# Gated FFN tail: which engine rounds the last hidden products, and the vector engine's order over the final blocks

A Trainium2 kernel in raw Bass, reviewed for correctness before it was run.

## The reference

~~~python
import numpy as np
import jax
import jax.numpy as jnp
def _softmax(x, axis=-1):
    return jax.nn.softmax(x, axis=axis)
def _gelu(x):
    return jax.nn.gelu(x, approximate=True)
def _silu(x):
    return jax.nn.silu(x)
def _sigmoid(x):
    return jax.nn.sigmoid(x)
def _layernorm(x, axis=-1, eps=1e-05):
    m = jnp.mean(x, axis=axis, keepdims=True)
    v = jnp.var(x, axis=axis, keepdims=True)
    return (x - m) / jnp.sqrt(v + eps)
def _scatter_add(tgt, idx, src, axis=0):
    return tgt.at[idx].add(src)
def _segment_sum(src, seg, n):
    return jax.ops.segment_sum(src, seg, n)
kernel_name = 'mk_xattn_ffn_d1_seqx_r8_947bfa'
def setup_inputs(seed: int=0):
    np.random.seed(seed)
    _w = jnp.asarray
    def _rec_inputs():
        import jax
        import jax.numpy as jnp
        _rk = jax.random.key(seed)
        x = -0.0005207 + 1.001 * jax.random.normal(jax.random.fold_in(_rk, 1), (16, 64, 128), jnp.float32)
        _lenS = 64 - jax.random.randint(jax.random.fold_in(_rk, 7), (16,), 0, max(1, 64 // 4) + 1, jnp.int32)
        _lenS2 = 64 - jax.random.randint(jax.random.fold_in(_rk, 8), (16,), 0, max(1, 64 // 4) + 1, jnp.int32)
        _ctx_512P = jax.random.normal(jax.random.fold_in(_rk, 11), (16, 16, 64), jnp.float32)
        _ctx_512c = jax.random.dirichlet(jax.random.fold_in(_rk, 511), 0.3 * jnp.ones((16,), jnp.float32), (16, 64))
        _ctx_512t = jnp.einsum('bsk,bkd->bsd', _ctx_512c, _ctx_512P)
        _ctx_512t = _ctx_512t * jax.lax.rsqrt(jnp.mean(jnp.square(_ctx_512t)) + 1e-12) * 0.953939
        ctx_512 = 0.502058 + 0.29099 * (_ctx_512t + 0.3 * jax.random.normal(jax.random.fold_in(_rk, 611), (16, 64, 64), jnp.float32))
        itok_BxS2xS_0_7 = jax.random.randint(jax.random.fold_in(_rk, 12), (16, 64, 64), 0, 8, jnp.int32)
        return (x, ctx_512, itok_BxS2xS_0_7)
    x, ctx_512, itok_BxS2xS_0_7 = _rec_inputs()
    def _L0_xattn_setup():
        import jax, jax.numpy as jnp
        import numpy as np
        key = jax.random.key(seed)
        k1, k2, k3, k4, k5 = jax.random.split(key, 5)
        B, K, S, E, I, D = (4, 2, 64, 8, 128, 256)
        x = jax.random.normal(k1, (B, S, I), dtype=jnp.float32)
        weights = jax.random.uniform(k2, (B, K, S), dtype=jnp.float32)
        ensembles = jax.random.randint(k3, (B, K, S), 0, E, dtype=jnp.int64)
        lim1 = float(np.sqrt(6.0 / (D + I)))
        proj_in = jax.random.uniform(k4, (E, D, I), dtype=jnp.float32, minval=-lim1, maxval=lim1)
        proj_out = jax.random.uniform(k5, (E, I, D), dtype=jnp.float32, minval=-lim1, maxval=lim1)
        return {'x': x, 'weights': weights, 'ensembles': ensembles, 'proj_in': proj_in, 'proj_out': proj_out}
    _L0_xattn_all = _L0_xattn_setup()
    _L0_xattn_in = {k: v for k, v in _L0_xattn_all.items() if k in ('proj_in', 'proj_out')}
    del _L0_xattn_all
    def _L0_ffn_setup():
        import jax, jax.numpy as jnp
        import numpy as np
        DIM = 128
        HIDDEN = 384
        SCALE = 1.0 / 127.0
        def _dequant(w_int, dtype):
            return w_int.astype(dtype) * jnp.asarray(SCALE, dtype)
        key = jax.random.key(seed)
        k_x, k_g, k_u, k_d = jax.random.split(key, 4)
        x = jax.random.normal(k_x, (4, 256, DIM), dtype=jnp.float32)
        w_gate = jax.random.randint(k_g, (HIDDEN, DIM), -127, 128, dtype=jnp.int32)
        w_up = jax.random.randint(k_u, (HIDDEN, DIM), -127, 128, dtype=jnp.int32)
        w_down = jax.random.randint(k_d, (DIM, HIDDEN), -127, 128, dtype=jnp.int32)
        return {'x': x, 'w_gate': w_gate, 'w_up': w_up, 'w_down': w_down}
    _L0_ffn_all = _L0_ffn_setup()
    _L0_ffn_in = {k: v for k, v in _L0_ffn_all.items() if k in ('w_gate', 'w_up', 'w_down')}
    del _L0_ffn_all
    return {'x': x, 'ctx_512': ctx_512, 'itok_BxS2xS_0_7': itok_BxS2xS_0_7, 'L0_xattn_proj_in': _L0_xattn_in['proj_in'], 'L0_xattn_proj_out': _L0_xattn_in['proj_out'], 'L0_ffn_w_gate': _L0_ffn_in['w_gate'], 'L0_ffn_w_up': _L0_ffn_in['w_up'], 'L0_ffn_w_down': _L0_ffn_in['w_down']}
def reference(x, ctx_512, itok_BxS2xS_0_7, L0_xattn_proj_in, L0_xattn_proj_out, L0_ffn_w_gate, L0_ffn_w_up, L0_ffn_w_down):
    import jax
    import jax.numpy as jnp
    def _L0_xattn_ref(x, weights, ensembles, proj_in, proj_out):
        import jax, jax.numpy as jnp
        import numpy as np
        E = proj_in.shape[0]
        h = jax.nn.relu(jnp.einsum('edi,bsi->bsed', proj_in, x))
        o = jnp.einsum('eid,bsed->bsei', proj_out, h)
        onehot = jax.nn.one_hot(ensembles, E, dtype=x.dtype)
        gate = jnp.einsum('bks,bkse->bse', weights, onehot)
        return jnp.einsum('bsei,bse->bsi', o, gate)
    def _L0_ffn_ref(x, w_gate, w_up, w_down):
        import jax, jax.numpy as jnp
        import numpy as np
        DIM = 128
        HIDDEN = 384
        SCALE = 1.0 / 127.0
        def _dequant(w_int, dtype):
            return w_int.astype(dtype) * jnp.asarray(SCALE, dtype)
        wg = _dequant(w_gate, x.dtype)
        wu = _dequant(w_up, x.dtype)
        wd = _dequant(w_down, x.dtype)
        gate = jnp.einsum('bsd,hd->bsh', x, wg)
        up = jnp.einsum('bsd,hd->bsh', x, wu)
        h = jax.nn.silu(gate) * up
        return jnp.einsum('bsh,dh->bsd', h, wd)
    x = x + _L0_xattn_ref(_layernorm(x, axis=-1), ctx_512, itok_BxS2xS_0_7, L0_xattn_proj_in, L0_xattn_proj_out)
    x = x + _L0_ffn_ref(_layernorm(x, axis=-1), L0_ffn_w_gate, L0_ffn_w_up, L0_ffn_w_down)
    return x
_drawn_inputs = setup_inputs
def setup_inputs(seed=0):
    import zlib
    import numpy as np
    out = dict(_drawn_inputs(seed))
    spreads = {}
    factors = {}
    for name, (base, spread) in spreads.items():
        noise = np.random.default_rng([zlib.crc32(name.encode()), seed]).standard_normal(out[name].shape)
        drawn = base * np.exp(spread * noise) if base else spread * noise
        out[name] = jnp.asarray(drawn.astype(out[name].dtype))
    for name, factor in factors.items():
        out[name] = (out[name] * factor).astype(out[name].dtype)
    return out
~~~

## The kernel before

This version passed the check below.

~~~python
import concourse.bass as bass
from concourse import mybir
from contextlib import ExitStack
def xattn_ffn_program(
    nc: bass.Bass,
    x_tok: bass.AP,
    x_feat: bass.AP,
    ctx_kt: bass.AP,
    ids_kt: bass.AP,
    w_experts: bass.AP,
    w_ffn: bass.AP,
    out_feat: bass.AP,
):
    f32 = mybir.dt.float32
    f32r = mybir.dt.float32r
    i32 = mybir.dt.int32
    ALU = mybir.AluOpType
    ACT = mybir.ActivationFunctionType
    P = 128
    E = w_experts.shape[1]
    T = x_feat.shape[1]
    N = 512
    Q = N // 2
    HALVES = T // N
    TILES = T // P
    TPH = N // P
    STEPS = HALVES * E
    CH = w_experts.shape[2] // 2 // P
    M = STEPS * CH
    HR = 4
    LAG = 3
    SPARE = (M - CH) % HR
    PR = 6
    MR = 3
    FC = w_ffn.shape[1] // 3 // P
    QUARTERS = T // Q
    K = QUARTERS * FC
    HI_BY_DVE = (K - 1,)
    BY_POOL = (0, 1, 2, 3, 4, 5, 7, 9)
    GROUPS = [range(0, 2), range(2, TPH), range(TPH, TILES), range(TILES, TILES + TPH),
              range(TILES + TPH, TILES + TPH + 2), range(TILES + TPH + 2, 2 * TILES)]
    BEHIND = 3
    OTHER_BANK = (1, 5)
    BY_DVE = [2, 2, 0, 0, 0, 0]
    ROUTING_AT = 5
    WARM = 9
    EPS = 1e-5
    SCALE = 1.0 / 127.0
    with ExitStack() as ctx:
        def sb(name, shape, dt=f32):
            return ctx.enter_context(nc.sbuf_tensor(name, shape, dt))
        def bank(name):
            return ctx.enter_context(nc.psum_tensor(name, [P, N], f32))
        def sem(name):
            return ctx.enter_context(nc.semaphore(name))
        xt = sb("xt", [P, TILES, P])
        acc = sb("acc", [P, T])
        cw = sb("cw", [P, T])
        ids = sb("ids", [P, T], i32)
        we = sb("we", [P, E, 2 * CH * P])
        wf = sb("wf", [P, 3 * FC * P], i32)
        ident = sb("ident", [P, P])
        ones = sb("ones", [P, P], f32r)
        zero = sb("zero", [P, N], f32r)
        neg_half = sb("neg_half", [P, TPH])
        table = sb("table", [P, 1])
        stats = sb("stats", [P, 2 * TILES, 6])
        mv = sb("mv", [P, 2 * TILES, 2])
        veps = sb("veps", [P, 2 * TILES])
        rstd = sb("rstd", [P, 2 * TILES])
        shift = sb("shift", [P, 2 * TILES])
        xn = sb("xn", [P, 2 * TILES, P])
        nh = sb("nh", [P, 2 * T], f32r)
        nl = sb("nl", [P, 2 * T], f32r)
        weh = sb("weh", [P, E, 2 * CH * P], f32r)
        wel = sb("wel", [P, E, 2 * CH * P], f32r)
        wff = sb("wff", [P, 3 * FC * P])
        wfh = sb("wfh", [P, 3 * FC * P], f32r)
        wfl = sb("wfl", [P, 3 * FC * P], f32r)
        chl = sb("chl", [P, T], f32r)
        msk = sb("msk", [P, MR, N], f32r)
        gbc = sb("gbc", [P, 2, N])
        gated = sb("gated", [P, 2, N])
        hh = sb("hh", [P, HR, N], f32r)
        hl = sb("hl", [P, HR, N], f32r)
        sg = sb("sg", [P, HR, Q])
        prod = sb("prod", [P, PR, Q])
        fh = sb("fh", [P, K, Q], f32r)
        fl = sb("fl", [P, K, Q], f32r)
        res = sb("res", [P, T])
        hid = [bank(f"hid{i}") for i in range(HR)]
        outp = [bank(f"outp{i}") for i in range(2)]
        gate_ps = bank("gate_ps")
        tr_ps = bank("tr_ps")
        x0_in = [sem(f"x0_in{i}") for i in range(2)]
        x1_in = sem("x1_in")
        cw_in = [sem(f"cw_in{h}") for h in range(HALVES)]
        ids_in = [sem(f"ids_in{h}") for h in range(HALVES)]
        we_in = [sem(f"we_in{e}") for e in range(E)]
        wf_in = sem("wf_in")
        acc_in = sem("acc_in")
        zero_ready = sem("zero_ready")
        zeroed = sem("zeroed")
        ones_ready = sem("ones_ready")
        ident_ready = sem("ident_ready")
        stats_ready = sem("stats_ready")
        aggr_ready = sem("aggr_ready")
        veps_ready = sem("veps_ready")
        rstd_ready = sem("rstd_ready")
        shift_ready = sem("shift_ready")
        y_turned = sem("y_turned")
        n_turned = sem("n_turned")
        norm_ready = sem("norm_ready")
        norm_act_ready = sem("norm_act_ready")
        nh_ready = sem("nh_ready")
        nl_ready = sem("nl_ready")
        w_float = sem("w_float")
        w_hi = sem("w_hi")
        w_lo = sem("w_lo")
        chi_ready = sem("chi_ready")
        chl_ready = sem("chl_ready")
        mask_ready = sem("mask_ready")
        gate_done = sem("gate_done")
        gbc_ready = sem("gbc_ready")
        hid_done = sem("hid_done")
        hh_ready = sem("hh_ready")
        hl_ready = sem("hl_ready")
        out_done = sem("out_done")
        gated_ready = sem("gated_ready")
        acc_done = sem("acc_done")
        acc_last = sem("acc_last")
        up_done = sem("up_done")
        sg_ready = sem("sg_ready")
        prod_ready = sem("prod_ready")
        fh_ready = sem("fh_ready")
        fl_pool_ready = sem("fl_pool_ready")
        fl_ready = sem("fl_ready")
        down_done = sem("down_done")
        sum_scaled = sem("sum_scaled")
        res_ready = sem("res_ready")
        res_last = sem("res_last")
        stored = sem("stored")
        block = ctx.enter_context(nc.Block())
        def half(t, h):
            return t[:, h * N:(h + 1) * N]
        def quarter(t, q):
            return t[:, q * Q:(q + 1) * Q]
        def group_cols(g):
            return slice(GROUPS[g].start * P, GROUPS[g].stop * P)
        def group_bank(g):
            return gate_ps if g in OTHER_BANK else tr_ps
        def step_sum(n, c=slice(0, N)):
            return hid[SPARE][:, 0:Q] if (n == STEPS - 1 and c.start > 0) else outp[n % 2][:, c]
        def turned_tile(g, i):
            b = i - GROUPS[g].start
            return group_bank(g)[:, b * P:(b + 1) * P]
        def ffn_block(b):
            return slice(b * FC * P, (b + 1) * FC * P)
        def lo_taken(engine, k):
            by_pool = sum(1 for j in BY_POOL if j <= k)
            if k in BY_POOL:
                engine.wait_ge(fl_pool_ready, by_pool)
            else:
                engine.wait_ge(fl_ready, k + 1 - by_pool)
        @block.sync
        def _(sp):
            def load_weights_of_choices(h):
                sp.dma_start(half(cw, h), half(ctx_kt, h)).then_inc(cw_in[h], 16)
            def load_choices(h):
                sp.dma_start(half(ids, h), half(ids_kt, h)).then_inc(ids_in[h], 16)
            def load_expert(e):
                sp.dma_start(we[:, e, :], w_experts[:, e, :]).then_inc(we_in[e], 16)
            for i in range(2):
                sp.dma_start(xt[:, 2 * i:2 * i + 2, :], x_tok[:, 2 * i:2 * i + 2, :]).then_inc(x0_in[i], 16)
            load_expert(0)
            load_expert(1)
            load_weights_of_choices(0)
            load_expert(2)
            load_choices(0)
            sp.dma_start(xt[:, TPH:TILES, :], x_tok[:, TPH:TILES, :]).then_inc(x1_in, 16)
            load_expert(3)
            sp.dma_start(acc[:, :], x_feat).then_inc(acc_in, 16)
            for e in range(4, E):
                load_expert(e)
            load_weights_of_choices(1)
            load_choices(1)
            sp.dma_start(wf[:, :], w_ffn).then_inc(wf_in, 16)
            for q in range(QUARTERS):
                if q < QUARTERS - 1:
                    sp.wait_ge(res_ready, q + 1)
                else:
                    sp.wait_ge(res_last, 1)
                sp.dma_start(quarter(out_feat, q), quarter(res, q)).then_inc(stored, 16)
            sp.wait_ge(stored, 16 * QUARTERS)
        @block.gpsimd
        def _(pool):
            def lo_expert(e):
                pool.wait_ge(w_hi, e + 1)
                for parts in ((0, 1), (1, 2)) if e < 2 else ((0, 2),):
                    c = slice(parts[0] * CH * P, parts[1] * CH * P)
                    nc.gpsimd.tensor_tensor(wel[:, e, c], we[:, e, c], weh[:, e, c].bitcast(f32),
                                            ALU.subtract).then_inc(w_lo, parts[1] - parts[0])
            def lo_routing(h):
                pool.wait_ge(acc_done, ROUTING_AT + 1)
                pool.wait_ge(chi_ready, h + 1)
                low = half(chl, h)[P // 2:P, :]
                nc.gpsimd.tensor_tensor(low, half(cw, h)[P // 2:P, :], low.bitcast(f32),
                                        ALU.subtract).then_inc(chl_ready, 1)
            def lo_ffn(b):
                pool.wait_ge(w_float, b + 1)
                pool.wait_ge(w_hi, E + b + 1)
                c = ffn_block(b)
                nc.gpsimd.tensor_tensor(wfl[:, c], wff[:, c], wfh[:, c].bitcast(f32),
                                        ALU.subtract).then_inc(w_lo, 1)
            def reciprocal_root(g):
                pool.wait_ge(veps_ready, g + 1)
                r = slice(GROUPS[g].start, GROUPS[g].stop)
                nc.gpsimd.tensor_tensor(rstd[:, r], veps[:, r], neg_half[:, 0:len(GROUPS[g])],
                                        ALU.pow).then_inc(rstd_ready, 1)
            def accumulate(n, c=slice(0, N)):
                if n == 0:
                    pool.wait_ge(acc_in, 16)
                else:
                    pool.wait_ge(acc_done, n)
                if n == ROUTING_AT + 1:
                    pool.wait_ge(chl_ready, HALVES)
                pool.wait_ge(gated_ready, n + 1)
                a = half(acc, n // E)[:, c]
                nc.gpsimd.tensor_tensor(a, a, gated[:, n % 2, c], ALU.add).then_inc(acc_done, 1)
            def lo_prod(k):
                pool.wait_ge(fh_ready, k + 1)
                nc.gpsimd.tensor_tensor(fl[:, k, :], prod[:, k % PR, :], fh[:, k, :].bitcast(f32),
                                        ALU.subtract).then_inc(fl_pool_ready, 1)
            def add_rest(q):
                pool.wait_ge(sum_scaled, q + 1)
                nc.gpsimd.tensor_tensor(quarter(res, q), quarter(res, q), quarter(acc, q),
                                        ALU.add).then_inc(res_ready, 1)
            nc.gpsimd.memset(zero[:, :].bitcast(f32), 0.0).then_inc(zero_ready, 1)
            nc.gpsimd.memset(ident[:, :], 0.0).then_inc(zeroed, 1)
            nc.gpsimd.memset(neg_half[:, :], -0.5).then_inc(zeroed, 1)
            nc.gpsimd.memset(ones[:, :].bitcast(f32), 1.0).then_inc(ones_ready, 1)
            pool.wait_ge(zeroed, 2)
            nc.gpsimd.affine_select(out=ident[:, :], in_=ident[:, :], compare_op=ALU.not_equal, fill=1.0,
                                    base=0, pattern=[[-1, P]], channel_multiplier=1).then_inc(ident_ready, 1)
            reciprocal_root(0)
            reciprocal_root(1)
            for e in range(3):
                lo_expert(e)
            for n in range(STEPS - 1):
                if n == 0:
                    lo_expert(3)
                    lo_expert(4)
                    reciprocal_root(2)
                elif n + 4 < E:
                    lo_expert(n + 4)
                if E + 3 <= n < E + 6:
                    lo_ffn(n - E - 3)
                accumulate(n, slice(0, N) if n < STEPS - 2 else slice(Q, N))
                if n == ROUTING_AT:
                    lo_routing(1)
                if n == E:
                    reciprocal_root(3)
            pool.wait_ge(gated_ready, STEPS + 1)
            accumulate(STEPS - 1, slice(Q, N))
            for k in BY_POOL:
                if k in (0, 1):
                    reciprocal_root(4 + k)
                lo_prod(k)
                if k in (7, 9):
                    add_rest((k - 7) // 2)
            add_rest(2)
        @block.scalar
        def _(act):
            def hi_expert(e):
                act.wait_ge(we_in[e], 16)
                nc.scalar.activation(weh[:, e, :], we[:, e, :], ACT.Copy).then_inc(w_hi, 1)
            def float_ffn(b):
                act.wait_ge(wf_in, 16)
                c = ffn_block(b)
                nc.scalar.activation(wff[:, c], wf[:, c], ACT.Copy).then_inc(w_float, 1)
            def hi_ffn(b):
                act.wait_ge(wf_in, 16)
                c = ffn_block(b)
                nc.scalar.activation(wfh[:, c], wf[:, c], ACT.Copy).then_inc(w_hi, 1)
            def hi_routing(h):
                act.wait_ge(cw_in[h], 16)
                nc.scalar.activation(half(chl, h), half(cw, h), ACT.Copy).then_inc(chi_ready, 1)
            def normalise(g, j):
                act.wait_ge(shift_ready, g + 1)
                act.wait_ge(rstd_ready, g + 1)
                i = GROUPS[g][j]
                src = xt[:, i, :] if i < TILES else turned_tile(g, i)
                nc.scalar.activation(xn[:, i, :], src, ACT.Identity, bias=shift[:, i:i + 1],
                                     scale=rstd[:, i:i + 1]).then_inc(norm_act_ready, 1)
            def hi_norm(g):
                act.wait_ge(n_turned, g + 1)
                c = group_cols(g)
                nc.scalar.activation(nh[:, c], group_bank(g)[:, 0:c.stop - c.start],
                                     ACT.Copy).then_inc(nh_ready, 1)
            def gate_copy(n):
                act.wait_ge(gate_done, n + 1)
                if n >= 2:
                    act.wait_ge(gated_ready, n - 1)
                nc.scalar.activation(gbc[:, n % 2, :], gate_ps[:, :], ACT.Copy).then_inc(gbc_ready, 1)
            def hi_hidden(m):
                act.wait_ge(hid_done, m + 1)
                if m >= HR:
                    act.wait_ge(out_done, m - HR + 1)
                nc.scalar.activation(hh[:, m % HR, :], hid[m % HR][:, :], ACT.Relu).then_inc(hh_ready, 1)
            def silu(k):
                act.wait_ge(up_done, k + 1)
                if k >= HR:
                    act.wait_ge(prod_ready, k - HR + 1)
                nc.scalar.activation(sg[:, k % HR, :], hid[k % HR][:, 0:Q], ACT.Silu,
                                     scale=SCALE).then_inc(sg_ready, 1)
            def hi_prod(k):
                act.wait_ge(prod_ready, k + 1)
                nc.scalar.activation(fh[:, k, :], prod[:, k % PR, :], ACT.Copy).then_inc(fh_ready, 1)
            def scale_sum(q):
                act.wait_ge(down_done, FC * (q + 1))
                nc.scalar.activation(quarter(res, q), outp[q % 2][:, 0:Q], ACT.Copy,
                                     scale=SCALE * SCALE).then_inc(sum_scaled, 1)
            act.wait_ge(ones_ready, 1)
            nc.scalar.activation(table[:, :], ones[:, 0:1].bitcast(f32), ACT.Silu)
            hi_expert(0)
            hi_expert(1)
            hi_norm(0)
            hi_norm(1)
            hi_expert(2)
            for m in range(M):
                n = m // CH
                if m == 13:
                    hi_norm(2)
                if m == 30:
                    hi_norm(3)
                hi_hidden(m)
                if 8 <= m < 8 + TPH:
                    normalise(2, m - 8)
                if 25 <= m < 25 + TPH:
                    normalise(3, m - 25)
                if m % CH:
                    if n >= 1:
                        gate_copy(n - 1)
                    if E - 1 <= n < E + 2:
                        float_ffn(n + 1 - E)
                    if n == 0:
                        hi_expert(3)
                else:
                    if 1 <= n and n + 3 < E:
                        hi_expert(n + 3)
                    if n == ROUTING_AT:
                        hi_routing(1)
                    if E <= n < E + 3:
                        hi_ffn(n - E)
            gate_copy(STEPS - 1)
            silu(0)
            silu(1)
            hi_prod(0)
            silu(2)
            hi_prod(1)
            normalise(4, 0)
            normalise(4, 1)
            silu(3)
            hi_prod(2)
            hi_norm(4)
            normalise(5, 0)
            normalise(5, 1)
            silu(4)
            hi_prod(3)
            hi_norm(5)
            silu(5)
            hi_prod(4)
            for k in range(6, K):
                silu(k)
                if k - 1 not in HI_BY_DVE:
                    hi_prod(k - 1)
                if k in (8, 10):
                    scale_sum((k - 8) // 2)
            scale_sum(2)
        @block.vector
        def _(dve):
            def layernorm_stats(g, part=None):
                if g >= BEHIND:
                    dve.wait_ge(y_turned, g - BEHIND + 1)
                else:
                    dve.wait_ge((*x0_in, x1_in)[g], 16)
                tiles = GROUPS[g] if part is None else GROUPS[g][2 * part:2 * part + 2]
                for i in tiles:
                    src = xt[:, i, :] if i < TILES else turned_tile(g, i)
                    nc.vector.bn_stats(stats[:, i, :], src).then_inc(stats_ready, 1)
                for i in tiles:
                    dve.wait_ge(stats_ready, i + 1)
                    nc.vector.bn_aggr(mv[:, i, :], stats[:, i, :]).then_inc(aggr_ready, 1)
                if part == 0:
                    return
                dve.wait_ge(aggr_ready, GROUPS[g].stop)
                r = slice(GROUPS[g].start, GROUPS[g].stop)
                nc.vector.tensor_scalar(veps[:, r], mv[:, r, 1], EPS, None, ALU.add).then_inc(veps_ready, 1)
            def normalise(g):
                dve.wait_ge(rstd_ready, g + 1)
                r = slice(GROUPS[g].start, GROUPS[g].stop)
                nc.vector.scalar_tensor_tensor(out=shift[:, r], in0=mv[:, r, 0], scalar=-1.0, in1=rstd[:, r],
                                               op0=ALU.mult, op1=ALU.mult).then_inc(shift_ready, 1)
                for i in GROUPS[g][:BY_DVE[g]]:
                    src = xt[:, i, :] if i < TILES else turned_tile(g, i)
                    nc.vector.tensor_scalar(xn[:, i, :], src, mv[:, i, 0:1], rstd[:, i:i + 1],
                                            ALU.subtract, ALU.mult).then_inc(norm_ready, 1)
            def lo_norm(g):
                dve.wait_ge(nh_ready, g + 1)
                c = group_cols(g)
                nc.vector.tensor_tensor(nl[:, c], group_bank(g)[:, 0:c.stop - c.start], nh[:, c].bitcast(f32),
                                        ALU.subtract).then_inc(nl_ready, 1)
            def split_routing(h):
                dve.wait_ge(cw_in[h], 16)
                nc.vector.tensor_copy(half(chl, h), half(cw, h)).then_inc(chi_ready, 1)
                dve.wait_ge(chi_ready, h + 1)
                low = half(chl, h)[P // 2:P, :]
                nc.vector.tensor_tensor(low, half(cw, h)[P // 2:P, :], low.bitcast(f32),
                                        ALU.subtract).then_inc(chl_ready, 1)
            def mask(n):
                h = n // E
                if n % E == 0:
                    dve.wait_ge(ids_in[h], 16)
                    dve.wait_ge(chl_ready, h + 1)
                if n >= MR:
                    dve.wait_ge(gate_done, n - MR + 1)
                nc.vector.scalar_tensor_tensor(out=msk[:, n % MR, :], in0=half(ids, h), scalar=float(n % E),
                                               in1=half(chl, h).bitcast(f32),
                                               op0=ALU.is_equal, op1=ALU.mult).then_inc(mask_ready, 1)
            def lo_hidden(m):
                dve.wait_ge(hh_ready, m + 1)
                nc.vector.scalar_tensor_tensor(out=hl[:, m % HR, :], in0=hid[m % HR][:, :], scalar=0.0,
                                               in1=hh[:, m % HR, :].bitcast(f32),
                                               op0=ALU.max, op1=ALU.subtract).then_inc(hl_ready, 1)
            def apply_gate(n, c=slice(0, N)):
                dve.wait_ge(out_done, CH * (n + 1) - (1 if n == STEPS - 1 and c.start == 0 else 0))
                dve.wait_ge(gbc_ready, n + 1)
                if n >= 2:
                    dve.wait_ge(acc_done, n - 1)
                nc.vector.tensor_tensor(gated[:, n % 2, c], step_sum(n, c), gbc[:, n % 2, c],
                                        ALU.mult).then_inc(gated_ready, 1)
            def accumulate(n, c):
                a = half(acc, n // E)[:, c]
                nc.vector.tensor_tensor(a, a, gated[:, n % 2, c], ALU.add).then_inc(acc_last, 1)
            def multiply(k):
                dve.wait_ge(sg_ready, k + 1)
                if k >= PR:
                    lo_taken(dve, k - PR)
                nc.vector.tensor_tensor(prod[:, k % PR, :], hid[k % HR][:, Q:N], sg[:, k % HR, :],
                                        ALU.mult).then_inc(prod_ready, 1)
            def lo_prod(k):
                if k in HI_BY_DVE:
                    dve.wait_ge(prod_ready, k + 1)
                    nc.vector.tensor_copy(fh[:, k, :], prod[:, k % PR, :]).then_inc(fh_ready, 1)
                dve.wait_ge(fh_ready, k + 1)
                nc.vector.tensor_tensor(fl[:, k, :], prod[:, k % PR, :], fh[:, k, :].bitcast(f32),
                                        ALU.subtract).then_inc(fl_ready, 1)
            def finish(q):
                dve.wait_ge(down_done, FC * (q + 1))
                nc.vector.scalar_tensor_tensor(out=quarter(res, q), in0=outp[q % 2][:, 0:Q],
                                               scalar=SCALE * SCALE, in1=quarter(acc, q),
                                               op0=ALU.mult, op1=ALU.add).then_inc(res_last, 1)
            left, right = slice(0, Q), slice(Q, N)
            layernorm_stats(0)
            layernorm_stats(1)
            normalise(0)
            normalise(1)
            lo_norm(0)
            lo_norm(1)
            split_routing(0)
            for m in range(M):
                if m in (4, 5):
                    layernorm_stats(2, m - 4)
                if m == 7:
                    normalise(2)
                if m == 14:
                    lo_norm(2)
                if m in (22, 23):
                    layernorm_stats(3, m - 22)
                if m == 25:
                    normalise(3)
                lo_hidden(m)
                if m == 0:
                    mask(0)
                if m % CH:
                    if m < M - 1:
                        mask(m // CH + 1)
                elif m > LAG:
                    apply_gate((m - LAG) // CH)
            lo_norm(3)
            apply_gate(STEPS - 2)
            dve.wait_ge(acc_done, STEPS - 2)
            dve.wait_ge(gated_ready, STEPS - 1)
            accumulate(STEPS - 2, left)
            apply_gate(STEPS - 1, left)
            apply_gate(STEPS - 1, right)
            dve.wait_ge(acc_last, 1)
            dve.wait_ge(gated_ready, STEPS)
            accumulate(STEPS - 1, left)
            multiply(0)
            layernorm_stats(4)
            multiply(1)
            layernorm_stats(5)
            normalise(4)
            multiply(2)
            normalise(5)
            multiply(3)
            lo_norm(4)
            multiply(4)
            lo_norm(5)
            multiply(5)
            multiply(6)
            for k in range(7, K):
                multiply(k)
                if k - 1 not in BY_POOL:
                    lo_prod(k - 1)
            lo_prod(K - 1)
            finish(QUARTERS - 1)
        @block.tensor
        def _(pe):
            def warm_up():
                pe.wait_ge(zero_ready, 1)
                for _ in range(WARM):
                    nc.tensor.matmul(outp[1][:, :], zero[:, 0:P], zero[:, :], start=True, stop=True)
            def turn_norm(g):
                if g == 0:
                    pe.wait_ge(ident_ready, 1)
                elif g == 2:
                    pe.wait_ge(nl_ready, 1)
                if BY_DVE[g]:
                    pe.wait_ge(norm_ready, sum(BY_DVE[:g + 1]))
                if BY_DVE[g] < len(GROUPS[g]):
                    pe.wait_ge(norm_act_ready, GROUPS[g].stop - sum(BY_DVE[:g + 1]))
                for i in GROUPS[g]:
                    last = nc.tensor.transpose(turned_tile(g, i), xn[:, i, :], ident[:, :])
                last.then_inc(n_turned, 1)
            def turn_y(g):
                if g in OTHER_BANK:
                    pe.wait_ge(gbc_ready, STEPS)
                else:
                    pe.wait_ge(nl_ready, g)
                if g == BEHIND:
                    pe.wait_ge(acc_done, E)
                else:
                    pe.wait_ge(acc_last, CH)
                    if g > BEHIND + 1:
                        pe.wait_ge(acc_done, STEPS)
                for i in GROUPS[g]:
                    c = (i - TILES) * P
                    last = nc.tensor.transpose(turned_tile(g, i), acc[:, c:c + P], ident[:, :])
                last.then_inc(y_turned, 1)
            def gate(n):
                if n == 0:
                    pe.wait_ge(ones_ready, 1)
                    pe.wait_ge(nl_ready, 2)
                else:
                    pe.wait_ge(gbc_ready, n)
                pe.wait_ge(mask_ready, n + 1)
                nc.tensor.matmul(gate_ps[:, :], ones[:, :], msk[:, n % MR, :],
                                 start=True, stop=True).then_inc(gate_done, 1)
            def by_hi(dst, wh, wl, xh, start=True):
                nc.tensor.matmul(dst, wh, xh, start=start, stop=False)
                nc.tensor.matmul(dst, wl, xh, start=False, stop=False)
            def by_lo(dst, wh, xl, stop=True):
                return nc.tensor.matmul(dst, wh, xl, start=False, stop=stop)
            def first_products_by_quarters():
                pe.wait_ge(w_lo, 1)
                for q in range(2):
                    pe.wait_ge(nh_ready, q + 1)
                    for m in range(CH):
                        w = slice(m * P, (m + 1) * P)
                        by_hi(quarter(hid[m], q), weh[:, 0, w], wel[:, 0, w], quarter(nh, q))
                        if m == 0:
                            pe.wait_ge(nl_ready, q + 1)
                        last = by_lo(quarter(hid[m], q), weh[:, 0, w], quarter(nl, q))
                        if q == 1:
                            last.then_inc(hid_done, 1)
            def first_product(m):
                n, c = m // CH, m % CH
                h, e = n // E, n % E
                if c == 0 and h == 0:
                    pe.wait_ge(w_lo, 2 * e + 1)
                if c == 0 and e == 0:
                    pe.wait_ge(nh_ready, BEHIND)
                if m >= HR:
                    pe.wait_ge(hl_ready, m - HR + 1)
                w = slice(c * P, (c + 1) * P)
                by_hi(hid[m % HR][:, :], weh[:, e, w], wel[:, e, w], half(nh, h))
                if c == 0 and e == 0:
                    pe.wait_ge(nl_ready, BEHIND)
                by_lo(hid[m % HR][:, :], weh[:, e, w], half(nl, h)).then_inc(hid_done, 1)
            def second_product(m):
                n, c = m // CH, m % CH
                e = n % E
                if c == 0 and n < E:
                    pe.wait_ge(w_lo, 2 * e + 2)
                if c == 0 and n >= 2:
                    pe.wait_ge(gated_ready, n - 1)
                pe.wait_ge(hh_ready, m + 1)
                w = slice((CH + c) * P, (CH + c + 1) * P)
                by_hi(outp[n % 2][:, :], weh[:, e, w], wel[:, e, w], hh[:, m % HR, :], start=(c == 0))
                pe.wait_ge(hl_ready, m + 1)
                by_lo(outp[n % 2][:, :], weh[:, e, w], hl[:, m % HR, :],
                      stop=(c == CH - 1)).then_inc(out_done, 1)
            def last_products_by_quarters():
                n = STEPS - 1
                pe.wait_ge(gated_ready, n - 1)
                for q in range(2):
                    dst = step_sum(n, slice(q * Q, (q + 1) * Q))
                    for m in range(n * CH, M):
                        c = m % CH
                        w = slice((CH + c) * P, (CH + c + 1) * P)
                        xh, xl = (quarter(t[:, m % HR, :], q) for t in (hh, hl))
                        if q == 0:
                            pe.wait_ge(hh_ready, m + 1)
                        by_hi(dst, weh[:, E - 1, w], wel[:, E - 1, w], xh, start=(c == 0))
                        if q == 0:
                            pe.wait_ge(hl_ready, m + 1)
                        last = by_lo(dst, weh[:, E - 1, w], xl, stop=(c == CH - 1))
                        if q == 0 and c == 0:
                            gate(n)
                    last.then_inc(out_done, 1)
            def gate_up(k):
                q, c = k // FC, k % FC
                if k == 0:
                    pe.wait_ge(w_lo, 2 * E + 3)
                if k < HR:
                    pe.wait_ge(hl_ready, M - HR + k + 1)
                    if k == SPARE:
                        pe.wait_ge(gated_ready, STEPS + 1)
                else:
                    pe.wait_ge(prod_ready, k - HR + 1)
                xh, xl = (quarter(t, QUARTERS + q) for t in (nh, nl))
                blocks = [(quarter(hid[k % HR], b), slice((b * FC + c) * P, (b * FC + c + 1) * P))
                          for b in range(2)]
                if c == 0:
                    pe.wait_ge(nh_ready, BEHIND + max(1, q))
                for b, (dst, w) in enumerate(blocks):
                    by_hi(dst, wfh[:, w], wfl[:, w], xh)
                    if c == 0 and b == 0:
                        pe.wait_ge(nl_ready, BEHIND + max(1, q))
                    last = by_lo(dst, wfh[:, w], xl)
                last.then_inc(up_done, 1)
            def down(k):
                q, c = k // FC, k % FC
                if c == 0:
                    if q == 0:
                        pe.wait_ge(gated_ready, STEPS - 1)
                    elif q == 1:
                        pe.wait_ge(gated_ready, STEPS + 1)
                    else:
                        pe.wait_ge(sum_scaled, q - 1)
                w = slice((2 * FC + c) * P, (2 * FC + c + 1) * P)
                dst = outp[q % 2][:, 0:Q]
                pe.wait_ge(fh_ready, k + 1)
                by_hi(dst, wfh[:, w], wfl[:, w], fh[:, k, :], start=(c == 0))
                lo_taken(pe, k)
                by_lo(dst, wfh[:, w], fl[:, k, :], stop=(c == FC - 1)).then_inc(down_done, 1)
            warm_up()
            turn_norm(0)
            turn_norm(1)
            first_products_by_quarters()
            for m in range(CH, M + LAG - CH):
                if m == 13:
                    turn_norm(2)
                if m == 22:
                    turn_y(3)
                if m == 30:
                    turn_norm(3)
                if m < M:
                    first_product(m)
                if m >= LAG:
                    second_product(m - LAG)
                if m % CH and m > CH and m < M:
                    gate(m // CH - 1)
            last_products_by_quarters()
            gate_up(0)
            gate_up(1)
            turn_y(4)
            gate_up(2)
            turn_y(5)
            gate_up(3)
            gate_up(4)
            gate_up(5)
            down(0)
            turn_norm(4)
            down(1)
            gate_up(6)
            turn_norm(5)
            down(2)
            for k in range(7, K):
                gate_up(k)
                down(k - 4)
            for k in range(K - 4, K):
                down(k)
def kernel(x, ctx_512, itok_BxS2xS_0_7, L0_xattn_proj_in, L0_xattn_proj_out,
           L0_ffn_w_gate, L0_ffn_w_up, L0_ffn_w_down):
    import numpy as np
    import concourse.bacc as bacc
    from concourse import mybir
    from concourse.bass_utils import run_bass_kernel_spmd
    P = 128
    x = np.asarray(x)
    B, S, D = x.shape
    T = B * S
    win, wout = np.asarray(L0_xattn_proj_in), np.asarray(L0_xattn_proj_out)
    E, HID, _ = win.shape
    CH = HID // P
    rows = x.reshape(T, D)
    w_experts = np.concatenate(
        [win.transpose(2, 0, 1), wout.reshape(E, D, CH, P).transpose(3, 0, 2, 1).reshape(P, E, CH * D)], axis=2)
    down = np.asarray(L0_ffn_w_down).T
    w_ffn = np.concatenate(
        [np.asarray(L0_ffn_w_gate).T, np.asarray(L0_ffn_w_up).T,
         down.reshape(-1, P, D).transpose(1, 0, 2).reshape(P, -1)], axis=1)
    def choices_first(a):
        a = np.asarray(a).transpose(1, 0, 2).reshape(-1, T)
        return np.concatenate([a, a], axis=0)
    arrays = {
        "x_tok": rows.reshape(T // P, P, D).transpose(1, 0, 2),
        "x_feat": rows.T,
        "ctx_kt": choices_first(ctx_512),
        "ids_kt": choices_first(itok_BxS2xS_0_7),
        "w_experts": w_experts,
        "w_ffn": w_ffn,
    }
    arrays = {k: np.ascontiguousarray(v) for k, v in arrays.items()}
    nc = bacc.Bacc("TRN2", target_bir_lowering=False, num_devices=1)
    ins = [nc.dram_tensor(k, v.shape, mybir.dt.from_np(v.dtype), kind="ExternalInput").ap()
           for k, v in arrays.items()]
    out = nc.dram_tensor("out_feat", (D, T), mybir.dt.float32, kind="ExternalOutput").ap()
    xattn_ffn_program(nc, *ins, out)
    r = run_bass_kernel_spmd(nc, [arrays], core_ids=[0])
    return np.ascontiguousarray(r.results[0]["out_feat"].T).reshape(B, S, D)
~~~

## The change

The FFN splits each product `prod` into a rounded high part `fh` and a remainder `fl`, so that the down projection can run as three float32r matmuls. The change hands the rounding of block K-2 to the vector engine, which already does it for block K-1, and so takes one copy off the scalar engine near the end of the kernel. The vector engine now finishes both parts of block K-2 before it multiplies block K-1. This lets `down(K - 2)` start earlier and shortens the tail.

~~~diff
--- before.py
+++ after.py
@@ -34,9 +34,9 @@
     MR = 3
     FC = w_ffn.shape[1] // 3 // P
     QUARTERS = T // Q
     K = QUARTERS * FC
-    HI_BY_DVE = (K - 1,)
+    HI_BY_DVE = (K - 2, K - 1)
     BY_POOL = (0, 1, 2, 3, 4, 5, 7, 9)
     GROUPS = [range(0, 2), range(2, TPH), range(TPH, TILES), range(TILES, TILES + TPH),
               range(TILES + TPH, TILES + TPH + 2), range(TILES + TPH + 2, 2 * TILES)]
     BEHIND = 3
@@ -509,12 +509,14 @@
             multiply(4)
             lo_norm(5)
             multiply(5)
             multiply(6)
-            for k in range(7, K):
+            for k in range(7, K - 1):
                 multiply(k)
                 if k - 1 not in BY_POOL:
                     lo_prod(k - 1)
+            lo_prod(K - 2)
+            multiply(K - 1)
             lo_prod(K - 1)
             finish(QUARTERS - 1)
         @block.tensor
         def _(pe):
~~~

## The check

The check is the build for the chip, then a run in the instruction-level simulator with its race detector on. The run must end, and the outputs must be finite and agree with the reference within bounds. The ways it can end:

A. it passes
B. a data race: two accesses to the same memory (SBUF, PSUM or DRAM) that nothing orders, a PSUM bank conflict among them
C. a semaphore race: a wait that different increments can meet, or an increment or clear that is not ordered with a wait and can change what the wait sees
D. deadlock or hang: instructions wait on each other for ever, whether the build finds the cycle, the simulator stops, or the run times out
E. NaN or inf turns up in an output or on the way
F. wrong values: finite, but they differ from the reference by more than the check allows
G. a read of memory that was never written or still holds another tile's data, or an access out of bounds
H. the build refuses the kernel: no space, an operand or instruction that the hardware rules do not allow, or a check of the builder such as low-precision accumulation
I. the chip stops the program with an error

## The review, before the run

Sizes: T=1024, Q=256, FC=3, QUARTERS=4, so K=12. `HI_BY_DVE` is now (10, 11). `BY_POOL` leaves blocks 6, 8, 10 and 11 to the vector engine.

**Vector order after the change.** multiply 7, lo 6, multiply 8, multiply 9, lo 8, multiply 10, lo 10, multiply 11, lo 11, `finish(3)`. Each block is multiplied once, and each non-pool block is split once.

**Scalar order.** silu 8, hi 7, sum 0, silu 9, hi 8, silu 10, hi 9, sum 1, silu 11, sum 2. `hi_prod(10)` is skipped, so `fh_ready` gets 10 increments from scalar and 2 from vector. The total of 12 matches `down(11)`.

**`fh_ready`, the least trusted place.** Its waits are positional: `wait_ge(fh_ready, k + 1)` is taken to mean that blocks 0..k are written. That holds only if the increments come in block order.
- Before the change, vector's sole increment (block 11) followed `lo_prod(10)`, which waited for `fh_ready` ≥ 11. All eleven scalar increments therefore came first.
- Now the copy of block 10 waits only on `dve.wait_ge(prod_ready, k + 1)`, which is 11 and is vector's own count. The wait for `fh_ready` ≥ 11 comes after that copy's increment, too late to order it.
- Vector's latest earlier wait on this semaphore is 9, in `lo_prod(8)`. `multiply(10)` waits for `sg_ready` ≥ 11, which is `silu(10)`. On scalar, `hi_prod(9)` comes after `silu(10)`.
- The other wait in `multiply(10)` is `lo_taken(dve, 4)`, meaning `fl_pool_ready` ≥ 5, and it says nothing about block 9. On the PE, `gate_up(10)` follows `down(5)`, which also does not involve it.
- Scalar's tenth increment and vector's block-10 increment are therefore unordered, and either can take the count from 9 to 10.
- Two waits want 10 to mean that `fh[:, 9, :]` is written: pool's `lo_prod(9)` and the PE's `down(9)`. Either could be released by vector's copy of block 10 while scalar is still writing block 9.

With `multiply(11)` first, its wait for `sg_ready` ≥ 12 would have put `silu(11)`, and with it the earlier `hi_prod(9)`, ahead of the copy. The reorder removes that protection.

**Likely timing.** By the Trainium skill's "ScalarE: Activation LUTs", a 256-column activation with immediates costs about 186 + 213 ≈ 400 ns. Vector must run a PSUM multiply of similar length and then the copy. Scalar probably increments first, so the values may well come out right. That is timing and not order, and a race detector should still object. The code elsewhere keeps one semaphore per engine (`fl_pool_ready`/`fl_ready`, `res_ready`/`res_last`) or orders the engines by a wait (`accumulate` waits on `gated_ready` before `lo_routing`).

**Checked and safe.**
- Deadlock: `silu(11)` and `gate_up(11)` need `prod_ready` ≥ 8, and `lo_prod(10)` needs nothing from block 11. No cycle.
- `fl_ready`: the order 6, 8, 10, 11 gives 1 to 4; `lo_taken` asks for 2, 3 and 4 at blocks 8, 10 and 11.
- `prod` slots: block 10 uses slot 4 and block 11 uses slot 5; `multiply(11)` waits for `fl_pool_ready` ≥ 6, and no later block overwrites either slot.
- `sg[3]` and `hid[3]` for block 11: `silu(11)` and `gate_up(11)` wait for `multiply(7)`; `multiply(11)` waits for `silu(11)`.
- Output banks: `down(9)` waits for `sum_scaled` ≥ 2 before it restarts `outp[1]`, and `finish(3)` waits for `down_done` ≥ 12.
- Block 11's increment follows a wait for 11, so the count of 12 is unambiguous.
- Types and numerics: the float32-to-float32r `tensor_copy` was already used for block 11, and the split formula is unchanged. No new memory is allocated.

If this is not reported on the semaphore, the same hole would appear as a data race on `fh[:, 9, :]`.

Chances: A 7%, B 9%, C 79%, D 1%, E 1%, F 1%, G 1%, H 1%, I 0%.

Forecast: C

## The result

The version failed with a semaphore race.

~~~text
SemaphoreRace: DVE (I-783) increments semaphore 150:fh_ready from 10 to 11 and is not ordered after Pool (I-197)'s wait for it >= 10, which can be met by Activation (I-472) (incremented it to 10) and also by this update: on hardware the wait may pass after either.
~~~

## The repair

A later version passed the same check. Against the failing version:

~~~diff
--- before.py
+++ after.py
@@ -42,7 +42,7 @@
     BEHIND = 3
     OTHER_BANK = (1, 5)
     BY_DVE = [2, 2, 0, 0, 0, 0]
-    ROUTING_AT = 5
+    ROUTING_AT = 4
     WARM = 9
     EPS = 1e-5
     SCALE = 1.0 / 127.0
@@ -133,6 +133,7 @@
         sg_ready = sem("sg_ready")
         prod_ready = sem("prod_ready")
         fh_ready = sem("fh_ready")
+        fh_dve_ready = sem("fh_dve_ready")
         fl_pool_ready = sem("fl_pool_ready")
         fl_ready = sem("fl_ready")
         down_done = sem("down_done")
@@ -156,6 +157,11 @@
             return group_bank(g)[:, b * P:(b + 1) * P]
         def ffn_block(b):
             return slice(b * FC * P, (b + 1) * FC * P)
+        def hi_taken(engine, k):
+            if k in HI_BY_DVE:
+                engine.wait_ge(fh_dve_ready, HI_BY_DVE.index(k) + 1)
+            else:
+                engine.wait_ge(fh_ready, k + 1)
         def lo_taken(engine, k):
             by_pool = sum(1 for j in BY_POOL if j <= k)
             if k in BY_POOL:
@@ -329,13 +335,13 @@
             hi_expert(2)
             for m in range(M):
                 n = m // CH
-                if m == 13:
+                if m == 14:
                     hi_norm(2)
                 if m == 30:
                     hi_norm(3)
                 hi_hidden(m)
-                if 8 <= m < 8 + TPH:
-                    normalise(2, m - 8)
+                if 9 <= m < 9 + TPH:
+                    normalise(2, m - 9)
                 if 25 <= m < 25 + TPH:
                     normalise(3, m - 25)
                 if m % CH:
@@ -451,8 +457,8 @@
             def lo_prod(k):
                 if k in HI_BY_DVE:
                     dve.wait_ge(prod_ready, k + 1)
-                    nc.vector.tensor_copy(fh[:, k, :], prod[:, k % PR, :]).then_inc(fh_ready, 1)
-                dve.wait_ge(fh_ready, k + 1)
+                    nc.vector.tensor_copy(fh[:, k, :], prod[:, k % PR, :]).then_inc(fh_dve_ready, 1)
+                hi_taken(dve, k)
                 nc.vector.tensor_tensor(fl[:, k, :], prod[:, k % PR, :], fh[:, k, :].bitcast(f32),
                                         ALU.subtract).then_inc(fl_ready, 1)
             def finish(q):
@@ -473,7 +479,7 @@
                     layernorm_stats(2, m - 4)
                 if m == 7:
                     normalise(2)
-                if m == 14:
+                if m == 15:
                     lo_norm(2)
                 if m in (22, 23):
                     layernorm_stats(3, m - 22)
@@ -654,7 +660,7 @@
                         pe.wait_ge(sum_scaled, q - 1)
                 w = slice((2 * FC + c) * P, (2 * FC + c + 1) * P)
                 dst = outp[q % 2][:, 0:Q]
-                pe.wait_ge(fh_ready, k + 1)
+                hi_taken(pe, k)
                 by_hi(dst, wfh[:, w], wfl[:, w], fh[:, k, :], start=(c == 0))
                 lo_taken(pe, k)
                 by_lo(dst, wfh[:, w], fl[:, k, :], stop=(c == FC - 1)).then_inc(down_done, 1)
@@ -663,7 +669,7 @@
             turn_norm(1)
             first_products_by_quarters()
             for m in range(CH, M + LAG - CH):
-                if m == 13:
+                if m == 14:
                     turn_norm(2)
                 if m == 22:
                     turn_y(3)
~~~

## Which parts matter

Each of these was run through the same check:

- the repair without its part at lines 45 to 45 (from `ROUTING_AT = 5`) of the failing version: passed the check
- the repair without its part at lines 332 to 332 (from `if m == 13:`) of the failing version: passed the check
- the repair without its part at lines 476 to 476 (from `if m == 14:`) of the failing version: passed the check
- the repair without its part at lines 657 to 666 (from `pe.wait_ge(fh_ready, k + 1)`) of the failing version: deadlocked ("DeadlockException: Deadlock detected! / simulate(): machine quiescent with 18 timeline(s) still parked — deadlock: /   core 0 I-1376: parked on DeviceAcquire { device: Engine { engine: PE, component: WAIT_STAGE }, role: OTHER, parts: DeviceParts { mask: 65535, mode: 0 } }")
- only the part of the repair at lines 45 to 45 (from `ROUTING_AT = 5`) of the failing version: failed with a semaphore race, as before
- only the part of the repair at lines 136 to 159 (from `fl_pool_ready = sem("fl_pool_ready")`) of the failing version: failed with a semaphore race, as before

## Why

**What the count means.** `fh_ready` is read by position. `wait_ge(fh_ready, k + 1)` in both Pool's `lo_prod(k)` and the PE's `down(k)` takes a count of k + 1 to mean that `fh[:, 0..k, :]` is written. This holds only if increments arrive in block order.

**The lines at fault.** K is 12, so `HI_BY_DVE = (K - 2, K - 1)` makes the vector engine increment `fh_ready` for blocks 10 and 11, and the scalar engine for blocks 0 to 9. In `lo_prod`, the vector copy of block 10 waits only for `dve.wait_ge(prod_ready, k + 1)`, which the vector engine itself raises. `dve.wait_ge(fh_ready, k + 1)` stands after the copy and its increment, so it cannot hold them back.

Before that copy, the vector engine's highest wait on `fh_ready` is 9, in `lo_prod(8)`. `multiply(10)` waits for `sg_ready` 11, which is `silu(10)`, and on the scalar engine `hi_prod(9)` comes after `silu(10)`. So the scalar increment for block 9 and the vector increment for block 10 have no order between them.

**How the message arises.** Pool's wait for 10 is `lo_prod(9)`. The scalar engine's tenth increment is `hi_prod(9)`. The vector increment from 10 to 11 is block 10's copy, because block 11's copy comes after the vector engine has itself waited for 11. In the simulated run the scalar engine came first. With the two exchanged, the vector increment would be the tenth and would release Pool before block 9 was rounded. The PE's wait for 10 in `down(9)` is not exposed in this way: `down(9)` first waits for `sum_scaled` 2, which `scale_sum(1)` raises after `hi_prod(9)` on the scalar engine.

In the version before, the vector engine's one increment followed its own wait for 11 in `lo_prod(10)`, so all eleven scalar increments came first. By reading, moving `lo_prod(K - 2)` ahead of `multiply(K - 1)` matters too, since the wait for `silu(11)` would have put `hi_prod(9)` earlier. The new `HI_BY_DVE` without the new order was not run.

**What the repair does.** `fh_dve_ready` counts only vector copies and `fh_ready` only scalar ones. `lo_prod` increments the new semaphore, and `hi_taken` sends blocks 10 and 11 to counts 1 and 2 of it. Each semaphore then has one producer working in block order, so no count can be met by another engine's block. Pool needs no change, since its largest wait is 10. This cures the missing order and does not merely quiet the detector. The vector engine's new share and order are kept.

The declaration and `hi_taken` alone still raced, since nothing uses them. Without the part at lines 657 to 666 the program deadlocked. By code order, `down(10)` on the PE waits for `fh_ready` 11, while the scalar engine's last increment, `hi_prod(9)`, leaves it at 10 and no other producer remains. That part also holds the move of `turn_norm(2)` from 13 to 14, so the run alone does not separate the two; the count points at the wait.

**Unrelated lines.** `ROUTING_AT` alone left the race in place, and the repair passed without it. It also passed without the moved `hi_norm(2)` and without the moved `lo_norm(2)`. The shifted `normalise(2, m - 9)` and `turn_norm(2)` were not removed on their own; nothing in them touches `fh_ready`.

**A smaller repair, not run.** Placing `dve.wait_ge(fh_ready, k)` before the copy in `lo_prod` would restore the earlier kind of order on one semaphore.

## On a chip

It could do harm: if the vector copy of block 10 finished first, Pool could read `fh[:, 9, :]` before it is written, and then `fl[:, 9, :]` and the output could be wrong without an error. This rests on the code, on the tool's words that "on hardware the wait may pass after either", and on the Trainium skill's "Trainium Architecture — The Big Picture", by which engines run in parallel and are ordered only through semaphores. In the simulated run the scalar engine came first, so how often a chip would go wrong is not shown.

## The review in hindsight

The review named the right letter and the right pair of increments. The deciding step was to treat the count as positional and then list every wait the vector engine has passed before its copy of block 10: "Vector's latest earlier wait on this semaphore is 9, in `lo_prod(8)`", with `silu(10)` standing before `hi_prod(9)` on the scalar engine.

It also compared this with the version before, where `lo_prod(10)` waited for 11 before the only vector increment. That shows why the same `tensor_copy` had been harmless for block 11.

It named Pool's `lo_prod(9)`, which is the wait the tool reported, and it expected the scalar engine to increment first, which the message bears out. It also named the PE's `down(9)` as exposed, which by the code it is not: the wait for `sum_scaled` 2, which the review lists under the output banks, puts `down(9)` after `scale_sum(1)` and so after `hi_prod(9)`. Its statement that keeping `multiply(11)` first would have preserved the order follows from the code but was not run.

## What to carry to other kernels

When a change gives part of a stream of work to a second engine, check every semaphore whose count is taken to mean "blocks 0 to k are done". For each increment by the new producer, find the wait that stands before it and puts it after all lower-numbered increments; a wait after the increment does not serve. One semaphore per producer keeps one engine's increments from standing in for another's, though each producer's increments must still come in block order, and every consumer must then wait on the semaphore that is really raised: in the run that left out the part holding the PE's new wait, the program deadlocked.
